# Filler TensorE transposes at phase boundaries of the four-phase layer kernel, with reordered start-up credits in the query phase

A Trainium2 kernel in raw Bass, reviewed for correctness before it was run.

## The reference

~~~python
import numpy as np
import jax
import jax.numpy as jnp
def _softmax(x, axis=-1):
    return jax.nn.softmax(x, axis=axis)
def _gelu(x):
    return jax.nn.gelu(x, approximate=True)
def _silu(x):
    return jax.nn.silu(x)
def _sigmoid(x):
    return jax.nn.sigmoid(x)
def _layernorm(x, axis=-1, eps=1e-05):
    m = jnp.mean(x, axis=axis, keepdims=True)
    v = jnp.var(x, axis=axis, keepdims=True)
    return (x - m) / jnp.sqrt(v + eps)
def _scatter_add(tgt, idx, src, axis=0):
    return tgt.at[idx].add(src)
def _segment_sum(src, seg, n):
    return jax.ops.segment_sum(src, seg, n)
kernel_name = 'mk_flamingo_gated_d2_seqx_r4_39e561'
def setup_inputs(seed: int=0):
    np.random.seed(seed)
    _w = jnp.asarray
    def _rec_inputs():
        import jax
        import jax.numpy as jnp
        _rk = jax.random.key(seed)
        x = 7.22e-05 + 1 * jax.random.normal(jax.random.fold_in(_rk, 1), (16, 112, 512), jnp.float32)
        _lenS = 112 - jax.random.randint(jax.random.fold_in(_rk, 7), (16,), 0, max(1, 112 // 4) + 1, jnp.int32)
        _lenS2 = 375 - jax.random.randint(jax.random.fold_in(_rk, 8), (16,), 0, max(1, 375 // 4) + 1, jnp.int32)
        _ctx_2048P = jax.random.normal(jax.random.fold_in(_rk, 11), (16, 16, 512), jnp.float32)
        _ctx_2048c = jax.random.dirichlet(jax.random.fold_in(_rk, 511), 0.3 * jnp.ones((16,), jnp.float32), (16, 375))
        _ctx_2048t = jnp.einsum('bsk,bkd->bsd', _ctx_2048c, _ctx_2048P)
        _ctx_2048t = _ctx_2048t * jax.lax.rsqrt(jnp.mean(jnp.square(_ctx_2048t)) + 1e-12) * 0.953939
        ctx_2048 = 4.13588e-05 + 0.999923 * (_ctx_2048t + 0.3 * jax.random.normal(jax.random.fold_in(_rk, 611), (16, 375, 512), jnp.float32))
        _g = jax.random.normal(jax.random.fold_in(_rk, 9001), (2, 2), jnp.float32)
        _g = jnp.sign(_g) * jnp.maximum(jnp.abs(_g), 1.0) + (_g == 0) * 1.0
        g_xattn = _g[0]
        g_ffn = _g[1]
        return (x, ctx_2048, g_xattn, g_ffn)
    x, ctx_2048, g_xattn, g_ffn = _rec_inputs()
    def _L0_xattn_setup():
        import math
        import jax, jax.numpy as jnp
        import numpy as np
        HEADS = 16
        MASKED_BIAS = -10000.0
        def _mha(q, k, v):
            B, Sq, D = q.shape
            Sk = k.shape[-2]
            hd = D // HEADS
            qh = q.reshape(B, Sq, HEADS, hd).transpose(0, 2, 1, 3)
            kh = k.reshape(B, Sk, HEADS, hd).transpose(0, 2, 1, 3)
            vh = v.reshape(B, Sk, HEADS, hd).transpose(0, 2, 1, 3)
            scores = jnp.einsum('bhqd,bhkd->bhqk', qh, kh) / math.sqrt(hd)
            qi = jnp.arange(Sq)[:, None] + (Sk - Sq)
            ki = jnp.arange(Sk)[None, :]
            causal = ki <= qi
            scores = jnp.where(causal[None, None], scores, jnp.asarray(MASKED_BIAS, scores.dtype))
            attn = jax.nn.softmax(scores, axis=-1)
            out = jnp.einsum('bhqk,bhkd->bhqd', attn, vh)
            return out.transpose(0, 2, 1, 3).reshape(B, Sq, D)
        key = jax.random.key(seed)
        kq, kk, kv = jax.random.split(key, 3)
        B, S, D = (4, 256, 512)
        q = jax.random.normal(kq, (B, S, D), dtype=jnp.float32)
        k = jax.random.normal(kk, (B, S, D), dtype=jnp.float32)
        v = jax.random.normal(kv, (B, S, D), dtype=jnp.float32)
        return {'q': q, 'k': k, 'v': v}
    _L0_xattn_all = _L0_xattn_setup()
    _L0_xattn_in = {k: v for k, v in _L0_xattn_all.items() if k in ()}
    del _L0_xattn_all
    def _L0_ffn_setup():
        import jax, jax.numpy as jnp
        import numpy as np
        HIDDEN = 512
        INTER = 2048
        SCALE = 64.0
        def fwht(x):
            orig_shape = x.shape
            n = orig_shape[-1]
            x = x.reshape(-1, n)
            h = 1
            while h < n:
                x = x.reshape(-1, n // (2 * h), 2, h)
                a, b = (x[:, :, 0, :], x[:, :, 1, :])
                x = jnp.stack([a + b, a - b], axis=2).reshape(-1, n)
                h *= 2
            return (x / jnp.sqrt(jnp.asarray(n, x.dtype))).reshape(orig_shape)
        key = jax.random.key(seed)
        ks = jax.random.split(key, 8)
        inp = jax.random.normal(ks[0], (4, 512, HIDDEN), dtype=jnp.float32)
        SU_ug = jnp.where(jax.random.bernoulli(ks[1], 0.5, (HIDDEN,)), 1.0, -1.0).astype(jnp.float32)
        SU_dp = jnp.where(jax.random.bernoulli(ks[2], 0.5, (INTER,)), 1.0, -1.0).astype(jnp.float32)
        Wscale_ug = jax.random.uniform(ks[3], (2 * INTER,), jnp.float32, 0.5, 1.5)
        Wscale_dp = jax.random.uniform(ks[4], (HIDDEN,), jnp.float32, 0.5, 1.5)
        W_up = jax.random.normal(ks[5], (INTER, HIDDEN), dtype=jnp.float32) * 0.02
        W_gate = jax.random.normal(ks[6], (INTER, HIDDEN), dtype=jnp.float32) * 0.02
        W_down = jax.random.normal(ks[7], (HIDDEN, INTER), dtype=jnp.float32) * 0.02
        return {'input': inp, 'SU_ug': SU_ug, 'SU_dp': SU_dp, 'Wscale_ug': Wscale_ug, 'Wscale_dp': Wscale_dp, 'W_up': W_up, 'W_gate': W_gate, 'W_down': W_down}
    _L0_ffn_all = _L0_ffn_setup()
    _L0_ffn_in = {k: v for k, v in _L0_ffn_all.items() if k in ('SU_ug', 'SU_dp', 'Wscale_ug', 'Wscale_dp', 'W_up', 'W_gate', 'W_down')}
    del _L0_ffn_all
    def _L1_xattn_setup():
        import jax, jax.numpy as jnp
        import numpy as np
        HIDDEN = 512
        N_HEADS = 16
        N_KV_HEADS = 4
        HEAD_DIM = 128
        EPS = 1e-06
        def rms_norm(x, w, eps=EPS):
            xf = x.astype(jnp.float32)
            var = jnp.mean(xf * xf, axis=-1, keepdims=True)
            return w * (xf * jax.lax.rsqrt(var + eps)).astype(x.dtype)
        key = jax.random.key(seed)
        ks = jax.random.split(key, 8)
        B, S, S_ENC = (4, 512, 256)
        inner = N_HEADS * HEAD_DIM
        kv_dim = N_KV_HEADS * HEAD_DIM
        s = 0.02
        return {'hidden_states': jax.random.normal(ks[0], (B, S, HIDDEN), jnp.float32), 'encoder_hidden_states': jax.random.normal(ks[1], (B, S_ENC, HIDDEN), jnp.float32), 'Wq': jax.random.normal(ks[2], (HIDDEN, inner), jnp.float32) * s, 'Wk': jax.random.normal(ks[3], (HIDDEN, kv_dim), jnp.float32) * s, 'Wv': jax.random.normal(ks[4], (HIDDEN, kv_dim), jnp.float32) * s, 'Wo': jax.random.normal(ks[5], (inner, HIDDEN), jnp.float32) * s, 'q_norm_w': jnp.ones((HEAD_DIM,), jnp.float32), 'k_norm_w': jnp.ones((HEAD_DIM,), jnp.float32)}
    _L1_xattn_all = _L1_xattn_setup()
    _L1_xattn_in = {k: v for k, v in _L1_xattn_all.items() if k in ('Wq', 'Wk', 'Wv', 'Wo', 'q_norm_w', 'k_norm_w')}
    del _L1_xattn_all
    def _L1_ffn_setup():
        import jax, jax.numpy as jnp
        import numpy as np
        N_HEAD = 16
        N_EMBD = 512
        R = 8
        HEAD_DIM = N_EMBD // N_HEAD
        D_STD = HEAD_DIM - R
        THRESHOLD = 0.1
        B, T = (4, 256)
        key = jax.random.key(seed)
        k1, k2, k3, k4, k5 = jax.random.split(key, 5)
        fused_dim = 2 * N_HEAD * D_STD + N_EMBD + 2 * N_HEAD * R
        x = jax.random.normal(k1, (B, T, N_EMBD), dtype=jnp.float32)
        Wa = jax.random.normal(k2, (N_EMBD, fused_dim), dtype=jnp.float32) * 0.02
        Wp = jax.random.normal(k3, (N_EMBD, N_EMBD), dtype=jnp.float32) * 0.02
        w_std = jax.random.uniform(k4, (N_HEAD,), dtype=jnp.float32, minval=0.3, maxval=0.7)
        w_rec = jax.random.uniform(k5, (N_HEAD,), dtype=jnp.float32)
        return {'x': x, 'Wa': Wa, 'Wp': Wp, 'w_std': w_std, 'w_rec': w_rec}
    _L1_ffn_all = _L1_ffn_setup()
    _L1_ffn_in = {k: v for k, v in _L1_ffn_all.items() if k in ('Wa', 'Wp', 'w_std', 'w_rec')}
    del _L1_ffn_all
    return {'x': x, 'ctx_2048': ctx_2048, 'g_xattn': g_xattn, 'g_ffn': g_ffn, 'L0_ffn_SU_ug': _L0_ffn_in['SU_ug'], 'L0_ffn_SU_dp': _L0_ffn_in['SU_dp'], 'L0_ffn_Wscale_ug': _L0_ffn_in['Wscale_ug'], 'L0_ffn_Wscale_dp': _L0_ffn_in['Wscale_dp'], 'L0_ffn_W_up': _L0_ffn_in['W_up'], 'L0_ffn_W_gate': _L0_ffn_in['W_gate'], 'L0_ffn_W_down': _L0_ffn_in['W_down'], 'L1_xattn_Wq': _L1_xattn_in['Wq'], 'L1_xattn_Wk': _L1_xattn_in['Wk'], 'L1_xattn_Wv': _L1_xattn_in['Wv'], 'L1_xattn_Wo': _L1_xattn_in['Wo'], 'L1_xattn_q_norm_w': _L1_xattn_in['q_norm_w'], 'L1_xattn_k_norm_w': _L1_xattn_in['k_norm_w'], 'L1_ffn_Wa': _L1_ffn_in['Wa'], 'L1_ffn_Wp': _L1_ffn_in['Wp'], 'L1_ffn_w_std': _L1_ffn_in['w_std'], 'L1_ffn_w_rec': _L1_ffn_in['w_rec']}
def reference(x, ctx_2048, g_xattn, g_ffn, L0_ffn_SU_ug, L0_ffn_SU_dp, L0_ffn_Wscale_ug, L0_ffn_Wscale_dp, L0_ffn_W_up, L0_ffn_W_gate, L0_ffn_W_down, L1_xattn_Wq, L1_xattn_Wk, L1_xattn_Wv, L1_xattn_Wo, L1_xattn_q_norm_w, L1_xattn_k_norm_w, L1_ffn_Wa, L1_ffn_Wp, L1_ffn_w_std, L1_ffn_w_rec):
    import jax
    import jax.numpy as jnp
    def _L0_xattn_ref(q, k, v):
        import math
        import jax, jax.numpy as jnp
        import numpy as np
        HEADS = 16
        MASKED_BIAS = -10000.0
        def _mha(q, k, v):
            B, Sq, D = q.shape
            Sk = k.shape[-2]
            hd = D // HEADS
            qh = q.reshape(B, Sq, HEADS, hd).transpose(0, 2, 1, 3)
            kh = k.reshape(B, Sk, HEADS, hd).transpose(0, 2, 1, 3)
            vh = v.reshape(B, Sk, HEADS, hd).transpose(0, 2, 1, 3)
            scores = jnp.einsum('bhqd,bhkd->bhqk', qh, kh) / math.sqrt(hd)
            qi = jnp.arange(Sq)[:, None] + (Sk - Sq)
            ki = jnp.arange(Sk)[None, :]
            causal = ki <= qi
            scores = jnp.where(causal[None, None], scores, jnp.asarray(MASKED_BIAS, scores.dtype))
            attn = jax.nn.softmax(scores, axis=-1)
            out = jnp.einsum('bhqk,bhkd->bhqd', attn, vh)
            return out.transpose(0, 2, 1, 3).reshape(B, Sq, D)
        return _mha(q, k, v)
    def _L0_ffn_ref(input, SU_ug, SU_dp, Wscale_ug, Wscale_dp, W_up, W_gate, W_down):
        import jax, jax.numpy as jnp
        import numpy as np
        HIDDEN = 512
        INTER = 2048
        SCALE = 64.0
        def fwht(x):
            orig_shape = x.shape
            n = orig_shape[-1]
            x = x.reshape(-1, n)
            h = 1
            while h < n:
                x = x.reshape(-1, n // (2 * h), 2, h)
                a, b = (x[:, :, 0, :], x[:, :, 1, :])
                x = jnp.stack([a + b, a - b], axis=2).reshape(-1, n)
                h *= 2
            return (x / jnp.sqrt(jnp.asarray(n, x.dtype))).reshape(orig_shape)
        n = SU_ug.shape[0]
        x = input.reshape(-1, n)
        x = fwht(x * SU_ug) / SCALE
        x_up = x @ W_up.T * (Wscale_ug[:INTER] * SCALE)
        x_gate = x @ W_gate.T * (Wscale_ug[INTER:] * SCALE)
        x = jax.nn.silu(x_gate) * x_up
        x = fwht(x * SU_dp) / SCALE
        x = x @ W_down.T * (Wscale_dp * SCALE)
        return x.reshape(input.shape)
    def _L1_xattn_ref(hidden_states, encoder_hidden_states, Wq, Wk, Wv, Wo, q_norm_w, k_norm_w):
        import jax, jax.numpy as jnp
        import numpy as np
        HIDDEN = 512
        N_HEADS = 16
        N_KV_HEADS = 4
        HEAD_DIM = 128
        EPS = 1e-06
        def rms_norm(x, w, eps=EPS):
            xf = x.astype(jnp.float32)
            var = jnp.mean(xf * xf, axis=-1, keepdims=True)
            return w * (xf * jax.lax.rsqrt(var + eps)).astype(x.dtype)
        B, S, _ = hidden_states.shape
        S_enc = encoder_hidden_states.shape[1]
        groups = N_HEADS // N_KV_HEADS
        scale = 1.0 / HEAD_DIM ** 0.5
        q = (hidden_states @ Wq).reshape(B, S, N_HEADS, HEAD_DIM)
        k = (encoder_hidden_states @ Wk).reshape(B, S_enc, N_KV_HEADS, HEAD_DIM)
        v = (encoder_hidden_states @ Wv).reshape(B, S_enc, N_KV_HEADS, HEAD_DIM)
        q = rms_norm(q, q_norm_w)
        k = rms_norm(k, k_norm_w)
        k = jnp.repeat(k, groups, axis=2)
        v = jnp.repeat(v, groups, axis=2)
        scores = jnp.einsum('bqhd,bkhd->bhqk', q, k) * scale
        probs = jax.nn.softmax(scores, axis=-1)
        out = jnp.einsum('bhqk,bkhd->bqhd', probs, v)
        out = out.reshape(B, S, N_HEADS * HEAD_DIM)
        return out @ Wo
    def _L1_ffn_ref(x, Wa, Wp, w_std, w_rec):
        import jax, jax.numpy as jnp
        import numpy as np
        N_HEAD = 16
        N_EMBD = 512
        R = 8
        HEAD_DIM = N_EMBD // N_HEAD
        D_STD = HEAD_DIM - R
        THRESHOLD = 0.1
        B, T = (4, 256)
        Bx, Tx, C = x.shape
        H, D, Ds, r = (N_HEAD, HEAD_DIM, D_STD, R)
        s_std = jnp.sqrt(jnp.clip(w_std, 1e-08, None))
        s_rec = jnp.sqrt(jnp.clip(w_rec, 1e-08, None))
        col_scale = jnp.concatenate([jnp.repeat(s_std, Ds), jnp.repeat(s_std, Ds), jnp.ones((C,), dtype=x.dtype), jnp.repeat(s_rec, r), jnp.repeat(s_rec, r)])
        Wb = Wa * col_scale[None, :]
        fused = x @ Wb
        q_std_end = H * Ds
        k_std_end = q_std_end + H * Ds
        v_end = k_std_end + C
        q_low_end = v_end + H * r
        def heads(t, d):
            return t.reshape(Bx, Tx, H, d).transpose(0, 2, 1, 3)
        Q_std = heads(fused[..., :q_std_end], Ds)
        K_std = heads(fused[..., q_std_end:k_std_end], Ds)
        V = heads(fused[..., k_std_end:v_end], D)
        Q_low = heads(fused[..., v_end:q_low_end], r)
        K_low = heads(fused[..., q_low_end:], r)
        use_ra = (w_rec > THRESHOLD)[None, :, None, None]
        q_tail = jnp.where(use_ra, K_low, Q_low)
        k_tail = jnp.where(use_ra, Q_low, K_low)
        Qf = jnp.concatenate([Q_std, q_tail], axis=-1)
        Kf = jnp.concatenate([K_std, k_tail], axis=-1)
        scale = 1.0 / jnp.sqrt(jnp.asarray(D, dtype=x.dtype))
        scores = jnp.einsum('bhtd,bhsd->bhts', Qf, Kf) * scale
        causal = jnp.tril(jnp.ones((Tx, Tx), dtype=bool))
        scores = jnp.where(causal[None, None], scores, jnp.finfo(scores.dtype).min)
        attn = jax.nn.softmax(scores, axis=-1)
        out = jnp.einsum('bhts,bhsd->bhtd', attn, V)
        y = out.transpose(0, 2, 1, 3).reshape(Bx, Tx, C)
        return y @ Wp
    x = x + jnp.tanh(g_xattn[0]) * _L0_xattn_ref(_layernorm(x, axis=-1), ctx_2048, ctx_2048)
    x = x + jnp.tanh(g_ffn[0]) * _L0_ffn_ref(_layernorm(x, axis=-1), L0_ffn_SU_ug, L0_ffn_SU_dp, L0_ffn_Wscale_ug, L0_ffn_Wscale_dp, L0_ffn_W_up, L0_ffn_W_gate, L0_ffn_W_down)
    x = x + jnp.tanh(g_xattn[1]) * _L1_xattn_ref(_layernorm(x, axis=-1), ctx_2048, L1_xattn_Wq, L1_xattn_Wk, L1_xattn_Wv, L1_xattn_Wo, L1_xattn_q_norm_w, L1_xattn_k_norm_w)
    x = x + jnp.tanh(g_ffn[1]) * _L1_ffn_ref(_layernorm(x, axis=-1), L1_ffn_Wa, L1_ffn_Wp, L1_ffn_w_std, L1_ffn_w_rec)
    return x
_drawn_inputs = setup_inputs
def setup_inputs(seed=0):
    import zlib
    import numpy as np
    out = dict(_drawn_inputs(seed))
    spreads = {'g_ffn': (-1.0, 0.6), 'L1_xattn_q_norm_w': (1.0, 0.6), 'L1_xattn_k_norm_w': (1.0, 0.6)}
    factors = {'L0_ffn_Wscale_dp': 2.948, 'L1_ffn_w_std': 64.0, 'L1_ffn_w_rec': 58.397}
    for name, (base, spread) in spreads.items():
        noise = np.random.default_rng([zlib.crc32(name.encode()), seed]).standard_normal(out[name].shape)
        drawn = base * np.exp(spread * noise) if base else spread * noise
        out[name] = jnp.asarray(drawn.astype(out[name].dtype))
    for name, factor in factors.items():
        out[name] = (out[name] * factor).astype(out[name].dtype)
    return out
~~~

## The kernel before

This version passed the check below.

Parts that the change does not touch are left out, as marked.

~~~python
from contextlib import ExitStack
import concourse.bass as bass
from concourse import mybir
F32 = mybir.dt.float32
F32R = mybir.dt.float32r
U8 = mybir.dt.uint8
ALU = mybir.AluOpType
ACT = mybir.ActivationFunctionType
AX = mybir.AxisListType
B, S, T, D = 16, 112, 375, 512
P = 128
DC = D // P
H = 16
HD = D // H
G = 4
HPG = H // G
KC, KP = 3, T // 3
TE = T + 1
XHD = 128
INTER = 2048
R = 8
DS = HD - R
LN_EPS = 1e-5
RMS_EPS = 1e-6
PASSES = ((0, 0), (0, 1), (1, 0))
def f32(ap):
    return ap.bitcast(F32)
class Memory:
    def __init__(self, nc, phase, side="left"):
        self.nc, self.phase, self.side, self.stack = nc, phase, side, ExitStack()
    def __enter__(self):
        self.semaphores = []
        self.stack.__enter__()
        return self
    def __exit__(self, *what):
        done = self.stack.__exit__(*what)
        if self.semaphores:
            self.nc.clear_and_free_semaphores(self.semaphores)
            self.nc.all_engine_barrier()
        return done
    def sb(self, name, shape, dt=F32):
        return self.stack.enter_context(self.nc.sbuf_tensor(f"{self.phase}_{name}", shape, dt, side=self.side))
    def ps(self, name, shape, dt=F32):
        return self.stack.enter_context(self.nc.psum_tensor(f"{self.phase}_{name}", shape, dt))
    def sem(self, name):
        self.semaphores.append(self.nc.alloc_semaphore(f"{self.phase}_{name}"))
        return self.semaphores[-1]
    def block(self):
        return self.stack.enter_context(self.nc.Block())
def batches(eng, head, body, count=B):
    head((0, 0, 0))
    body(None, (0, 0, 0), (1, 1, 0))
    with eng.Fori(0, count // 2 - 1) as i:
        body((2 * i, 0, i), (2 * i + 1, 1, i), (2 * i + 2, 0, i + 1))
        body((2 * i + 1, 1, i), (2 * i + 2, 0, i + 1), (2 * i + 3, 1, i + 1))
    last = count // 2 - 1
    body((count - 2, 0, last), (count - 1, 1, last), None)
    body((count - 1, 1, last), None, None)
def constants(m):
    return {
        "ident": m.sb("ident", [P, P]),
        "hadamard": m.sb("hadamard", [P, P]),
        "neghalf": m.sb("neghalf", [P, H]),
        "rms_eps": m.sb("rms_eps", [P, G]),
        "ln_eps": m.sb("ln_eps", [P, 1]),
        "later": m.sb("later", [S, S], U8),
        "gates": m.sb("gates", [P, 4]),
        "qk_w": m.sb("qk_w", [P, 1]),
        "bn": m.sb("bn", [S, B, 6]),
        "mv": m.sb("mv", [S, B, 2]),
        "ve": m.sb("ve", [S, B]),
        "rstd": m.sb("rstd", [S, B, 1]),
    }
STAGE_V = KC * D
RAW = 2
WEIGHTS = ("q0", "k0", "q1", "k1", "q2", "k2", "q3", "k3", "v", "p")
CTX = 3
# ... lines 78 to 100 left out
def phase_a(nc, keep, io, ab):
    PAIRS = H // 2
    FINAL = PAIRS - 1
    STAGES = IC.bit_length() - 1
    DOWN_OPS = 2 * STAGES
    RING = 4
# ... lines 107 to 109 left out
    with Memory(nc, "a") as m:
# ... lines 111 to 152 left out
        HADAMARD_STAGES = P.bit_length() - 1
# ... lines 154 to 204 left out
        def _(sp):
# ... lines 206 to 216 left out
            def load_x(b):
                if b:
                    sp.wait_ge(xn_done, b)
                sp.dma_start(xin[:, :], io["x"][b, :, :]).then_inc(x_loaded, 16)
            def load_residual(b):
# ... lines 222 to 283 left out
            sp.dma_start(ab["down_scale"][:, :], row.broadcast_to([P, D])).then_inc(ab["scales_loaded"], 16)
            sp.wait_ge(w_split, 4)
            load_down(0)
            def load_lead(c):
# ... lines 288 to 331 left out
        def _(pool):
            pool.memset(keep["ident"][:, :], 0.0).then_inc(zeroed, 1)
            pool.memset(ones[:, :], 1.0).then_inc(zeroed, 1)
            pool.memset(keep["neghalf"][:, :], -0.5).then_inc(zeroed, 1)
# ... lines 336 to 345 left out
            def deviations(b):
                pool.wait_ge(x_moments, b + 1)
                pool.tensor_tensor(x_ve[:, :], x_mv[:, 1:2], keep["ln_eps"][0:S, :], ALU.add).then_inc(x_shifted, 1)
                pool.wait_ge(x_shifted, b + 1)
# ... lines 350 to 553 left out
        def _(dve):
# ... lines 555 to 587 left out
            def sum_keys(b, c):
                dve.wait_ge(squared, KC * b + c + 1)
                dve.tensor_reduce(ssq[:, :], squares[:, :].rearrange("p (g d) -> p g d", g=G), axis=AX.X, op=ALU.add).then_inc(ssq_done, 1)
            def scale_keys(b, c):
                dve.wait_ge(rk_done, KC * b + c + 1)
# ... lines 593 to 640 left out
            moments(0)
            dve.wait_ge(x_scaled, 1)
            dve.tensor_scalar(xn[:, :], xin[:, :], x_mv[:, 0:1], x_rstd[:, :], ALU.subtract, ALU.mult).then_inc(xn_done, 1)
            dve.wait_ge(later_set, 1)
            for c in range(KC):
# ... lines 646 to 707 left out
        def _(pe):
# ... lines 709 to 746 left out
            def turn_queries(b):
                pe.wait_ge(xn_done, b + 1)
                free_out("queries", b, 0)
                for n in range(DC):
# ... lines 751 to 766 left out
            def project(b, what, c, half):
                bank, ready = (keys, k_ready) if what == "k" else (values, v_ready)
                cols = slice(0, D) if what == "k" else slice(D, 2 * D)
                if half == 0:
                    if what == "v" and c == 2 and b >= 2:
                        pe.wait_ge(xr_split, b - 1)
                    if b == 0 and c == 0 and what == "v":
                        pe.wait_ge(w_split, 4)
                    if what == "k":
                        pe.wait_ge(kn_done, KC * b + c + 1)
# ... lines 777 to 784 left out
                for n, (s, r, k) in enumerate(passes):
                    if n // 6 == half:
                        if early and n in (0, 4):
                            pe.wait_ge(w_hi, 2 if n else 1)
                        if early and n in (8, 10):
                            pe.wait_ge(w_split, 2 if n == 10 else 1)
                        last = pe.matmul(bank[0:KP, :], kT[s][:, b % 2, k, c * KP:(c + 1) * KP], w[r][:, k, cols],
                                         start=n == 0, stop=n == len(passes) - 1)
# ... lines 793 to 860 left out
            scores(0, 0)
            project(0, "k", 0, 0)
            for b in range(B + 1):
                cur, before, after = b < B, 0 < b <= B, b + 1 < B
                for n in range(PAIRS):
                    if n % 2 == 0:
                        if cur and n + 2 < PAIRS:
                            scores(b, n // 2 + 1)
                        elif after:
                            scores(b + 1, 0)
                    if cur:
                        turn_probs(b, n, 0)
                    if n == 0 and before:
                        weigh(b - 1, G - 1)
                    if n == 0 and b == B:
                        pe.wait_ge(ab["scales_loaded"], 48)
                        pe.transpose(turned[:, 0:3 * IC], scale_rows[:, :], ident[0:3 * IC, 0:3 * IC]).then_inc(scales_turned, 1)
                    if n in (2, 4, 6) and cur:
                        weigh(b, n // 2 - 1)
                    if n == 0 and after:
                        turn_ctx(b + 1, 0)
                    if n == 1 and before:
                        turn_back(b - 1)
                    if n == 1 and cur:
                        project(b, "k", 0, 1)
                    if n == 3 and after:
                        turn_ctx(b + 1, 2)
                    if n == 3 and cur:
                        project(b, "k", 1, 0)
                    if n == 5 and cur:
                        project(b, "v", 1, 1)
                    if n == 5 and b >= 2 and cur:
                        turn_z(b - 2)
                    if n == 6 and b >= 2 and cur:
                        rotate_z(b - 2)
                    if n == 7 and cur:
                        project(b, "v", 2, 0)
                    if cur:
                        turn_probs(b, n, 1)
                    if n == 2 and cur:
                        project(b, "v", 0, 1)
                    if n == 4 and cur:
                        project(b, "v", 1, 0)
                    if n == 6 and cur:
                        project(b, "k", 2, 1)
# ... lines 906 to 928 left out
IC = INTER // P
NG = 4
BPG = B // NG
GS = BPG * S
def phase_b(nc, keep, io, ab, bq):
    TILES = (4, 4, 2, 4)
    LEAD = 2
    LATE = 4
    ORDER = {7: 0, 9: 1, 11: 2, 13: 3}
    NORMAL = 3 * IC + 4
    SPLIT = {3 * IC + 7: 0, 3 * IC + 8: 1, 3 * IC + 9: 2, 3 * IC + 10: 3}
    THRESHOLD = 0.1
    CLIP = 1e-8
    QS, KS, QL, KL = 0, H * DS, 2 * H * DS + D, 2 * H * DS + D + H * R
    WIDTH = KL + H * R
    final = B - 1
    GROUPS = len(TILES)
    WIDE = 4 * P
    STEPS = IC * GROUPS
# ... lines 948 to 952 left out
    with Memory(nc, "b") as m:
# ... lines 954 to 1110 left out
        def _(act):
# ... lines 1112 to 1119 left out
            for t in range(STEPS):
                g, c, p, width = place(t)
                if t == LATE + 1:
                    act.wait_ge(z_turned, 1)
                    act.activation(zT[:, :], gate[LATE % 2][:, 0:DC * S], ACT.Copy).then_inc(z_copied, 1)
                act.wait_ge(gu_ready, t + 1)
                act.activation(silu[:, p, 0:width], gate[p][:, 0:width], ACT.Silu, scale=ug_scale[:, IC + c:IC + c + 1]).then_inc(silu_done, 1)
                if g == 0:
                    act.wait_ge(down_scaled, c + 1)
# ... lines 1129 to 1267 left out
                pe.wait_ge(h_done, LATE + 1)
                for c in range(DC):
                    last = pe.transpose(gate[LATE % 2][:, c * S:(c + 1) * S], z[:, 0, c * P:(c + 1) * P], keep["ident"][0:S, 0:S])
                last.then_inc(z_turned, 1)
            def rotate_late():
                pe.wait_ge(z_copied, 1)
                pe.matmul(up[LATE % 2][:, 0:DC * S], keep["hadamard"][:, :], zT[:, :], start=True, stop=True).then_inc(z_rotated, 1)
            for c in range(DC):
                last = pe.transpose(y[3][:, c * S:(c + 1) * S], z[:, 0, c * P:(c + 1) * P], keep["ident"][0:S, 0:S])
            last.then_inc(early_turned, 1)
            project(0)
            pe.wait_ge(early_copied, 1)
            pe.matmul(y[2][:, 0:DC * S], keep["hadamard"][:, :], zT[:, :], start=True, stop=True).then_inc(early_rotated, 1)
            for t in range(1, STEPS):
                project(t)
                if t == LATE + 1:
                    turn_late()
                reduce(t - 1)
                if t == LATE + 1:
                    rotate_late()
            reduce(STEPS - 1)
def phase_c_queries(nc, keep, io, wo, bq, qd):
    TILES = B * S // P
    LAG = 2
    QW = G * D
    SPLIT_WO = 2
    FIRST_LO = [s for s, r in PASSES].index(1)
    WEIGHTS_AT = ((1, 2), (3,), (), ())
    TURN_X = 1
    with Memory(nc, "q") as m:
        w_raw = bq["raw"][:, :].rearrange("p (c n) -> p c n", c=DC)
        w = [m.sb(f"w_{n}", [P, DC, QW - D], F32R) for n in ("hi", "lo")]
        xT = [m.sb(f"xT_{n}", [P, 2, DC, P], F32R) for n in ("hi", "lo")]
        qT = m.sb("qT", [P, 2, H, P])
        xin = bq["xin"]
        x_bn, x_mv = m.sb("x_bn", [P, 2, 6]), m.sb("x_mv", [P, 2, 2])
        x_ve, x_rstd = m.sb("x_ve", [P, 2]), m.sb("x_rstd", [P, 2])
        xn = bq["xn"]
        squares = qd["squares"]
        ssq = m.sb("ssq", [P, 2, G])
        ssq_eps = m.sb("ssq_eps", [P, 2, G])
        rq = m.sb("rq", [P, 2, G])
        qn = qd["qn"]
# ... lines 1311 to 1327 left out
        def _(sp):
# ... lines 1329 to 1332 left out
            def body(before, cur, after):
                if after:
                    if before:
                        sp.wait_ge(xn_done, before[0] + 1)
                    load_x(*after)
                if cur and not before:
                    sp.wait_ge(w_split, G)
                wo_heads = io["Wo"].rearrange("(h p) n -> p h n", p=P)
                if cur:
                    if before:
                        sp.wait_ge(wo_split, before[0] + 1)
                    sp.dma_start(wo_raw[:, cur[0], :], wo_heads[:, cur[0], :]).then_inc(wo_loaded[cur[1]], 16)
                if cur and not after:
# ... lines 1346 to 1357 left out
        def _(pool):
            def deviations(b, p, half):
                pool.wait_ge(x_moments, b + 1)
                pool.tensor_tensor(x_ve[:, p:p + 1], x_mv[:, p, 1:2], keep["ln_eps"][:, :], ALU.add).then_inc(x_shifted, 1)
                pool.wait_ge(x_shifted, b + 1)
                pool.tensor_tensor(x_rstd[:, p:p + 1], x_ve[:, p:p + 1], keep["neghalf"][:, 0:1], ALU.pow).then_inc(x_scaled, 1)
            def body(before, cur, after):
                if after:
                    deviations(*after)
                for n in range(G if cur else 0):
                    t = G * cur[0] + n + 1
                    pool.wait_ge(ssq_done, t + 1)
                    pool.tensor_tensor(ssq_eps[:, n % 2, :], ssq[:, n % 2, :], keep["rms_eps"][:, :], ALU.add).then_inc(eps_done, 1)
                    pool.wait_ge(eps_done, t)
# ... lines 1372 to 1374 left out
        def _(act):
# ... lines 1376 to 1390 left out
            def body(before, cur, after):
                for n in range(G):
                    if cur and not before:
                        for part in WEIGHTS_AT[n]:
                            weights_hi(part)
                    if cur:
                        act.wait_ge(q_ready, G * cur[0] + n + 1)
                        act.wait_ge(ssq_done, G * cur[0] + n + 1)
                        act.activation(squares[:, :], q_bank[n][:, :], ACT.Square, scale=float(XHD) ** -0.5).then_inc(squared, 1)
                    if n == (SPLIT_WO if cur else 0) and before:
                        h, p, half = before
                        act.wait_ge(wo_loaded[p], 16 * half + 16)
                        act.activation(wo[0][:, h, :], wo_raw[:, h, :], ACT.Copy).then_inc(wo_hi, 1)
                        if not cur:
                            act.wait_ge(wo_rest_loaded, 16)
                            act.activation(wo[0][:, TILES:H, :], wo_raw[:, TILES:H, :], ACT.Copy).then_inc(wo_hi, 1)
                    late = cur if n >= LAG else before
                    if late:
                        copy_queries(*late, (n - LAG) % G)
                    if n == TURN_X and after:
                        head(after)
            batches(act, head, body, TILES)
        @block.vector
        def _(dve):
            for signal, credit in ((qn_done, G), (x_split, 1), (ssq_done, 1), (wo_split, 1), (w_split, 1)):
                dve.sem_inc(signal, credit)
            for signal in (x_counted, x_moments, x_shifted, x_scaled, xn_done):
                dve.sem_inc(signal, 1)
            dve.sem_inc(x_loaded[0], 16)
            for n in range(2):
                dve.sem_inc(q_stored[n], 16)
            def moments(b, p, half):
                dve.wait_ge(x_loaded[p], 16 * half + 16)
                dve.bn_stats(x_bn[:, p, :], xin[:, p, :]).then_inc(x_counted, 1)
                tile = b + 1
                if not isinstance(tile, int):
                    tile = dve.to_reg(tile)
                    dve.wait_ge(w_loaded[0], 16)
                dve.wait_ge(x_counted, tile)
                dve.bn_aggr(x_mv[:, p, :], x_bn[:, p, :]).then_inc(x_moments, 1)
            def normalize(b, p, half):
                dve.wait_ge(x_scaled, b + 1)
                dve.tensor_scalar(xn[:, :], xin[:, p, :], x_mv[:, p, 0:1], x_rstd[:, p:p + 1],
                                  ALU.subtract, ALU.mult).then_inc(xn_done, 1)
            def x_lo(b, p, half):
                dve.wait_ge(x_hi, b + 1)
                dve.tensor_tensor(xT[1][:, p, :, :], x_bank[:, 0:DC * P].rearrange("p (c s) -> p c s", c=DC),
                                  f32(xT[0][:, p, :, :]), ALU.subtract).then_inc(x_split, 1)
            def head(cur):
                x_lo(*cur)
            def weights_lo(n):
                dve.wait_ge(w_hi, n + 1)
                dve.tensor_tensor(weights(1, n), w_raw[:, :, n * D:(n + 1) * D], f32(weights(0, n)), ALU.subtract).then_inc(w_split, 1)
            def sum_squares(b, n):
                t = G * b + n + 1
                dve.wait_ge(squared, t)
                dve.tensor_reduce(ssq[:, n % 2, :], squares[:, :].rearrange("p (h d) -> p h d", h=G), axis=AX.X, op=ALU.add).then_inc(ssq_done, 1)
            def scale(b, n):
                t = G * b + n + 1
                dve.wait_ge(rq_done, t)
                dve.wait_ge(q_turned, t)
                dve.tensor_tensor(qn[:, n % 2, :].rearrange("p (h d) -> p h d", h=G), q_bank[n][:, :].rearrange("p (h d) -> p h d", h=G),
                                  rq[:, n % 2, :].unsqueeze(2).broadcast_to([P, G, XHD]), ALU.mult).then_inc(qn_done, 1)
            def body(before, cur, after):
                for n in range(G):
# ... lines 1456 to 1470 left out
                    if n == (SPLIT_WO if cur else 0) and before:
                        h = before[0]
                        dve.wait_ge(wo_hi, h + 1)
                        dve.tensor_tensor(wo[1][:, h, :], wo_raw[:, h, :], f32(wo[0][:, h, :]), ALU.subtract).then_inc(wo_split, 1)
                        if not cur:
                            dve.wait_ge(wo_hi, TILES + 1)
                            dve.tensor_tensor(wo[1][:, TILES:H, :], wo_raw[:, TILES:H, :], f32(wo[0][:, TILES:H, :]), ALU.subtract).then_inc(wo_split, 1)
                    if n == TURN_X and after:
                        x_lo(*after)
            batches(dve, head, body, TILES)
        @block.tensor
        def _(pe):
            pe.sem_inc(q_turned, 2)
            ident = keep["ident"]
            def head(cur):
                b = cur[0]
                pe.wait_ge(xn_done, b + 1)
                pe.wait_ge(x_split, b + 1)
                for c in range(DC):
                    last = pe.transpose(x_bank[:, c * P:(c + 1) * P], xn[:, c * P:(c + 1) * P], ident[:, :])
                last.then_inc(x_turned, 1)
            def project(b, p, n):
                if n == 0:
                    pe.wait_ge(x_hi, b + 1)
                pe.wait_ge(qn_done, G * b + n + 1)
                for k, (s, r) in enumerate(PASSES):
                    if n == 0 and k == FIRST_LO:
                        pe.wait_ge(x_split, b + 1 + 1)
                    for c in range(DC):
                        last = pe.matmul(q_bank[n][:, :], xT[s][:, p, c, :], weights(r, n)[:, c, :],
                                         start=k == 0 and c == 0, stop=k == len(PASSES) - 1 and c == DC - 1)
                last.then_inc(q_ready, 1)
            def turn(b, n):
                t = G * b + n + 1
                pe.wait_ge(qn_done, t + G)
                pe.wait_ge(q_copied, t)
                for h in range(G):
                    last = pe.transpose(t_bank[n % 2][:, h * P:(h + 1) * P], qn[:, n % 2, h * P:(h + 1) * P], ident[:, :])
                last.then_inc(q_turned, 1)
            def body(before, cur, after):
                for n in range(G):
                    if cur and not before:
                        pe.wait_ge(w_split, n + 1)
                    if cur:
                        project(cur[0], cur[1], n)
                    late = cur if n >= LAG else before
                    if late:
                        turn(late[0], (n - LAG) % G)
                    if n == TURN_X and after:
                        head(after)
            batches(pe, head, body, TILES)
def phase_c_attention(nc, keep, io, wo, qd, cd):
    HEADS = B * H
    GROUPS = B * G
    SLOTS = HEADS // 2
    AHEAD, RING = 4, 4
    LAG = 6
    TOKENS = 3 * P
    TILES = B * S // P
    SPREAD = (5, 4, 5, 4, 5, 4, 5) + (G,) * (TILES // 2)
    def tile_at(s):
        first = G
        for i, n in enumerate(SPREAD):
            if n + first > s >= first:
                return i, range(H * (s - first) // n, H * (s - first + 1) // n)
            first += n
            first = max(first, G * ((P * (i + 2) - 1) // S))
        return None, ()
    def pieces(b):
        first = b * S % TOKENS
# ... lines 1541 to 1545 left out
    with Memory(nc, "c") as m:
# ... lines 1547 to 1575 left out
        def _(sp):
# ... lines 1577 to 1592 left out
            def store(i):
                sp.wait_ge(x_done, i + 1)
                sp.dma_start(by_tiles(io["x3"])[i, :, :], xout[:, i % 2, :]).then_inc(x_stored[i % 2], 16)
                if i == TILES - 1:
                    return
# ... lines 1598 to 1625 left out
        def _(pool):
# ... lines 1627 to 1633 left out
            def deviations(i):
                pool.wait_ge(x_moments, i + 1)
                pool.tensor_tensor(x_ve[:, i % 2:i % 2 + 1], x_mv[:, i % 2, 1:2], keep["ln_eps"][:, :], ALU.add).then_inc(x_shifted, 1)
                pool.wait_ge(x_shifted, i + 1)
                pool.tensor_tensor(x_rstd[:, i % 2:i % 2 + 1], x_ve[:, i % 2:i % 2 + 1], keep["neghalf"][:, 0:1], ALU.pow).then_inc(x_scaled, 1)
            def queries_lo(t):
                pool.wait_ge(q_hi, t + 1)
# ... lines 1641 to 1662 left out
        def _(act):
# ... lines 1664 to 1678 left out
            def exps(n):
                act.wait_ge(max_done, n + 1)
                if n >= AHEAD:
                    act.wait_ge(turned_ready, n - AHEAD + 1)
                c = n % (2 * H)
                act.activation(probs[:, n % AHEAD, :], score[n % AHEAD][0:S, 0:T], ACT.Exp, bias=nmax[:, c:c + 1],
# ... lines 1685 to 1730 left out
        def _(dve):
# ... lines 1732 to 1737 left out
            def maximum(n):
                c = n % (2 * H)
                dve.wait_ge(scores_ready, n + 1)
                dve.tensor_reduce(nmax[:, c:c + 1], score[n % AHEAD][0:S, 0:T], axis=AX.X, op=ALU.max, negate=True).then_inc(max_done, 1)
            def reciprocals(n):
                c = n % (2 * H)
# ... lines 1744 to 1765 left out
            def moments(i):
                dve.wait_ge(x_done, i + 1)
                dve.bn_stats(x_bn[:, i % 2, :], xout[:, i % 2, :]).then_inc(x_counted, 1)
                dve.wait_ge(x_counted, i + 1)
                dve.bn_aggr(x_mv[:, i % 2, :], x_bn[:, i % 2, :]).then_inc(x_moments, 1)
            def normalize(i):
                dve.wait_ge(x_scaled, i + 1)
                if i >= 2:
                    dve.wait_ge(n_stored[i % 2], 16 * (i // 2))
# ... lines 1775 to 1803 left out
        def _(pe):
            ident = keep["ident"]
            def scores(n):
# ... lines 1807 to 1810 left out
                if n >= AHEAD:
                    pe.wait_ge(probs_ready, n - AHEAD + 1)
                for i, (s, r) in enumerate(PASSES):
                    if j == 0 and s + r:
# ... lines 1815 to 1826 left out
                pe.wait_ge(pT_split, HPG * t + HPG)
                pe.wait_ge(v_split, t + 1)
                if t:
                    pe.wait_ge(o_split, t)
                for n, (s, r) in enumerate(PASSES):
                    for c in range(KC):
                        last = pe.matmul(outp[:, 0:HPG * S], v[s][:, t % RING, c, :], pT[r][:, t % 2, c, :, :].rearrange("p j s -> p (j s)"),
                                         start=n == 0 and c == 0, stop=n == len(PASSES) - 1 and c == KC - 1)
                last.then_inc(out_ready, 1)
            def project(s):
                i, heads = tile_at(s)
                for h in heads:
                    place = slice(i * P % TOKENS, i * P % TOKENS + P)
                    t = G * ((P * (i + 1) - 1) // S) + h // HPG
                    pe.wait_ge(o_split, t + 1)
                    if h == 0 and i:
                        pe.wait_ge(x_done, i)
                    for n, (s, r) in enumerate(PASSES):
                        last = pe.matmul(y[:, :], oT[s][:, h, place], wo[r][:, h, :], start=h == 0 and n == 0,
                                         stop=h == H - 1 and n == len(PASSES) - 1)
                    last.then_inc(projected, 1)
            for n in range(AHEAD):
                scores(n)
            for u in range(SLOTS + 5):
                for n in (2 * u, 2 * u + 1):
                    if n < HEADS:
                        turn(n)
                for n in (2 * u + AHEAD, 2 * u + AHEAD + 1):
                    if n < HEADS:
                        scores(n)
                if u % 2 and 3 <= u < SLOTS + 3:
                    weigh((u - 3) // 2)
                if u % 2 == 0 and u >= LAG:
                    project((u - LAG) // 2)
def phase_d(nc, keep, io, qd, cd):
    SETS, RING, V_RING = 2, 4, 5
    QUADS = B * G
    SLOTS = QUADS // 2
    SPAN = SLOTS // NG
    V0 = 2 * H * DS
    LOWEST = -3.4028234663852886e38
    SPARE = 256
    scale = float(HD) ** -0.5
    weights = WEIGHTS
    FIRST_BLOCKS = "x0 x1 x2 x3 q0 k0 q1 k1 q2 k2 q3 k3"
    SCORES_AFTER = "q2"
    START = {0: "v0 v1", 1: "v2 v3"}
    SECOND_TURNED = {0: "x0 x1", 1: "x2 x3"}
    TURNED = {-2: "x0", -1: "x1", 0: "x2", 1: "x3"}
    LATER = {2: "q0", 3: "k0 q1", 4: "k1", 5: "q2 k2", 6: "q3", 7: "k3 v0", 8: "v1", 9: "v2 v3"}
    LAST = {2: "q0", 3: "k0 q1", 4: "k1", 5: "q2 k2", 6: "q3", 7: "k3", 8: "v0", 10: "v1", 12: "v2", 14: "v3"}
    LATE = 11
    WP_PARTS = 2
    def blocks(u):
        found = [(0, name) for name in START.get(u, "").split()]
        for g in range(1, NG):
# ... lines 1883 to 1893 left out
    FIRST = len(first_blocks)
# ... lines 1895 to 1900 left out
    with Memory(nc, "f") as m:
# ... lines 1902 to 1933 left out
        block = m.block()
        def bank(g, name):
            n = uses.index((g, name))
            return (*work, turned, outp)[n % 4] if n < FIRST else work[n % 2]
# ... lines 1938 to 1945 left out
        def _(sp):
            def load_normal(b):
                if b >= BPG:
                    sp.wait_ge(work_ready, number(b // BPG - 1, "x3"))
                sp.dma_start(xn[b % BPG], io["xn3"][b, :, :]).then_inc(xn_loaded[b % BPG], 16)
            def load_weight(name):
                if name == "v":
                    sp.dma_start(wide_raw[:, :, :], io["Wa"].rearrange("(c p) n -> p c n", p=P)[:, :, V0:V0 + D]).then_inc(w_loaded[name], 16)
                elif name == "p":
                    sp.wait_ge(w_split, weights.index("v") + 1)
                    sp.dma_start(wide_raw[:, :, :], io["Wp"].rearrange("(c p) n -> p c n", p=P)).then_inc(w_loaded[name], 16)
                else:
                    if int(name[1]) >= 2:
                        sp.wait_ge(w_split, weights.index(name[0] + str(int(name[1]) - 2)) + 1)
                    sp.dma_start(raw_of(name), io["wa"][int(name[1]) + (G if name[0] == "k" else 0), :, :, :]).then_inc(w_loaded[name], 16)
            def load_residual(b):
                if b >= 2:
                    sp.wait_ge(x_done, b - 1)
                sp.dma_start(xin[:, b % 2, :], io["x3"][b, :, :]).then_inc(xin_loaded[b % 2], 16)
            def store(b):
                sp.wait_ge(x_done, b + 1)
# ... lines 1967 to 1991 left out
        def _(pool):
            for t in range(QUADS):
# ... lines 1994 to 1997 left out
                if t == 1:
                    pool.wait_ge(x_moments, 1)
                    pool.tensor_tensor(x_ve[:, :], x_mv[:, 1:2], keep["ln_eps"][:, :], ALU.add).then_inc(x_shifted, 1)
                    pool.wait_ge(x_shifted, 1)
                    pool.tensor_tensor(x_rstd[:, :], x_ve[:, :], keep["neghalf"][:, 0:1], ALU.pow).then_inc(x_scaled, 1)
        @block.scalar
        def _(act):
# ... lines 2005 to 2073 left out
        def _(dve):
            dve.memset(score[0:S, :, SPARE:SPARE + S], LOWEST).then_inc(lowest_set, 1)
            dve.wait_ge(lowest_set, 1)
            def output_weights_lo(n):
# ... lines 2078 to 2080 left out
            def weights_lo(name):
                dve.wait_ge(w_hi, weights.index(name) + 1)
                if name == "v":
                    dve.tensor_tensor(w[1][:, :, 2 * D:], wide_raw[:, :, :], f32(w[0][:, :, 2 * D:]), ALU.subtract).then_inc(w_split, 1)
                else:
                    dve.tensor_tensor(w[1][:, :, weight_of(name)], raw_of(name), f32(w[0][:, :, weight_of(name)]), ALU.subtract).then_inc(w_split, 1)
            def item_lo(g, name):
                if name[0] == "v":
# ... lines 2089 to 2147 left out
            weights_lo("v")
            dve.bn_stats(x_bn[:, :], tile_out).then_inc(x_counted, 1)
            dve.wait_ge(x_counted, 1)
            dve.bn_aggr(x_mv[:, :], x_bn[:, :]).then_inc(x_moments, 1)
            for u in range(SLOTS + 3):
                for b in finished(u - 1):
# ... lines 2154 to 2174 left out
                if u == 0:
                    dve.wait_ge(x_scaled, 1)
                    dve.tensor_scalar(tile_norm, tile_out, x_mv[:, 0:1], x_rstd[:, 0:1], ALU.subtract, ALU.mult).then_inc(n_done, 1)
        @block.tensor
        def _(pe):
# ... lines 2180 to 2192 left out
            def run_item(g, name):
                out, n = bank(g, name), int(name[1])
                free_bank(g, name)
                if name[0] == "x":
# ... lines 2197 to 2200 left out
                    return
                pe.wait_ge(work_hi, number(g, "x3"))
                if g == 0:
                    pe.wait_ge(w_split, weights.index("v" if name[0] == "v" else name) + 1)
                for m_, (s, r) in enumerate(PASSES):
                    if m_ == 1:
                        pe.wait_ge(work_lo, split_number(g, "x3"))
                    for c in range(DC):
                        flags = dict(start=m_ == 0 and c == 0, stop=m_ == len(PASSES) - 1 and c == DC - 1)
# ... lines 2210 to 2214 left out
            def scores(t, half):
                b, i = divmod(t, G)
                g, j = divmod(b, BPG)
                if half == 0:
                    if t == 0:
                        pe.wait_ge(lowest_set, 1)
                    if t >= SETS:
                        pe.wait_ge(probs_ready, t - SETS + 1)
                    pe.wait_ge(work_lo, max(split_number(g, f"q{i}"), split_number(g, f"k{i}")))
                else:
# ... lines 2225 to 2252 left out
                    h = HPG * i + n
                    last = pe.matmul(outp[rows(n), i * S:(i + 1) * S], v[:, b % V_RING, h * HD:(h + 1) * HD], pT[:, t % 2, n, :],
                                     start=True, stop=True)
                if i == G - 1:
                    last.then_inc(out_ready, 1)
            def project(b):
                pe.wait_ge(o_split, b + 1)
                free_bank(b, "y")
                if b == 0:
                    pe.wait_ge(wp_split, WP_PARTS)
                for n, (s, r) in enumerate(PASSES):
                    for c in range(DC):
                        last = pe.matmul(bank(b, "y")[0:S, :], oT[s][:, c, :], wp[r][:, c, :], start=n == 0 and c == 0,
                                         stop=n == len(PASSES) - 1 and c == DC - 1)
                last.then_inc(y_ready, 1)
            def next_scores(u):
                for half in range(2):
                    for t in (2 * u, 2 * u + 1):
                        scores(t, half)
            for g, name in first_blocks:
                run_item(g, name)
                if name == SCORES_AFTER:
                    next_scores(0)
            for u in range(SLOTS + 2):
                if u + 1 < SLOTS:
                    next_scores(u + 1)
                if 0 < u <= SLOTS:
                    weigh(2 * u - 2)
                    weigh(2 * u - 1)
                if u < SLOTS:
                    turn(2 * u)
                for g, name in blocks(u)[:1]:
                    run_item(g, name)
                for b in finished(u):
                    if not blocks(u):
                        project(b)
                if u < SLOTS:
                    turn(2 * u + 1)
                for g, name in blocks(u)[1:]:
                    run_item(g, name)
                for b in finished(u):
                    if blocks(u):
                        project(b)
                for g, name in turns(u):
                    run_item(g, name)
def flamingo_layers(nc, ins, out):
    io = dict(ins, out=out)
    for name in ("x1", "x2", "x3"):
        io[name] = nc.dram_tensor(name, [B, S, D], F32).ap()
    io["xn3"] = nc.dram_tensor("xn3", [B, S, D], F32).ap()
    io["k1"] = nc.dram_tensor("k1", [B, P, G, TE], F32).ap()
    io["v1"] = nc.dram_tensor("v1", [B, KP, KC, D], F32).ap()
    io["wug"] = nc.dram_tensor("wug", [IC, P, 2, D], F32).ap()
    io["wdn"] = nc.dram_tensor("wdn", [IC, P, D], F32).ap()
    io["xt"] = nc.dram_tensor("xt", [2, P, DC, B * S], F32).ap()
    io["q1"] = nc.dram_tensor("q1", [P, H, B * S], F32).ap()
    io["wa"] = nc.dram_tensor("wa", [2 * G, P, DC, P], F32).ap()
# ... lines 2310 to 2350 left out
_INS = {"x": "x", "ctx": "ctx_2048", "g_xattn": "g_xattn", "g_ffn": "g_ffn"}
# ... lines 2352 to 2356 left out
def kernel(**inputs):
# ... lines 2358 to 2363 left out
    for short, name in _INS.items():
        a = _np.ascontiguousarray(inputs[name])
        arrays[f"in_{name}_dram"] = a
        ins[short] = nc.dram_tensor(f"in_{name}_dram", a.shape, _mybir.dt.from_np(a.dtype), kind="ExternalInput").ap()
    out = nc.dram_tensor("out_0_dram", (B, S, D), F32, kind="ExternalOutput").ap()
# ... lines 2369 to 2372 left out
~~~

## The change

The TensorE clock falls back when the array sits idle at the seams between phases, so the next burst of matmuls starts at half rate. A helper, `keep_busy`, issues throw-away transposes of the identity into a PSUM bank that holds nothing live, at the tail or head of each phase where TensorE would otherwise wait. In the query phase the vector engine's start-up credits are also reordered, so that those TensorE waits on first are granted first. No result depends on the filler output.

~~~diff
--- before.py
+++ after.py
@@ -46,8 +46,11 @@
         self.semaphores.append(self.nc.alloc_semaphore(f"{self.phase}_{name}"))
         return self.semaphores[-1]
     def block(self):
         return self.stack.enter_context(self.nc.Block())
+def keep_busy(pe, keep, bank, count):
+    for _ in range(count):
+        pe.transpose(bank, keep["ident"][:, :], keep["ident"][:, :])
 def batches(eng, head, body, count=B):
     head((0, 0, 0))
     body(None, (0, 0, 0), (1, 1, 0))
     with eng.Fori(0, count // 2 - 1) as i:
@@ -878,10 +881,14 @@
                     if n in (2, 4, 6) and cur:
                         weigh(b, n // 2 - 1)
                     if n == 0 and after:
                         turn_ctx(b + 1, 0)
+                    if n == 1 and b == B:
+                        keep_busy(pe, keep, keys[:, 0:P], 8)
                     if n == 1 and before:
                         turn_back(b - 1)
+                    if n == 1 and b == B:
+                        keep_busy(pe, keep, keys[:, 0:P], 6)
                     if n == 1 and cur:
                         project(b, "k", 0, 1)
                     if n == 3 and after:
                         turn_ctx(b + 1, 2)
@@ -1285,8 +1292,9 @@
                 reduce(t - 1)
                 if t == LATE + 1:
                     rotate_late()
             reduce(STEPS - 1)
+            keep_busy(pe, keep, gate[(STEPS - 1) % 2][:, 0:P], 9)
 def phase_c_queries(nc, keep, io, wo, bq, qd):
     TILES = B * S // P
     LAG = 2
     QW = G * D
@@ -1411,11 +1419,11 @@
                         head(after)
             batches(act, head, body, TILES)
         @block.vector
         def _(dve):
-            for signal, credit in ((qn_done, G), (x_split, 1), (ssq_done, 1), (wo_split, 1), (w_split, 1)):
+            for signal, credit in ((xn_done, 1), (x_split, 1), (qn_done, G), (w_split, 1), (ssq_done, 1), (wo_split, 1)):
                 dve.sem_inc(signal, credit)
-            for signal in (x_counted, x_moments, x_shifted, x_scaled, xn_done):
+            for signal in (x_counted, x_moments, x_shifted, x_scaled):
                 dve.sem_inc(signal, 1)
             dve.sem_inc(x_loaded[0], 16)
             for n in range(2):
                 dve.sem_inc(q_stored[n], 16)
@@ -1509,14 +1517,20 @@
                 last.then_inc(q_turned, 1)
             def body(before, cur, after):
                 for n in range(G):
                     if cur and not before:
+                        if n == 0:
+                            keep_busy(pe, keep, q_bank[G - 1][:, 0:P], 5)
                         pe.wait_ge(w_split, n + 1)
                     if cur:
                         project(cur[0], cur[1], n)
+                    if n == 1 and not cur:
+                        keep_busy(pe, keep, q_bank[0][:, 0:P], 20)
                     late = cur if n >= LAG else before
                     if late:
                         turn(late[0], (n - LAG) % G)
+                    if n == 1 and not cur:
+                        keep_busy(pe, keep, q_bank[0][:, 0:P], 8)
                     if n == TURN_X and after:
                         head(after)
             batches(pe, head, body, TILES)
 def phase_c_attention(nc, keep, io, wo, qd, cd):
@@ -1844,8 +1858,9 @@
                     for n, (s, r) in enumerate(PASSES):
                         last = pe.matmul(y[:, :], oT[s][:, h, place], wo[r][:, h, :], start=h == 0 and n == 0,
                                          stop=h == H - 1 and n == len(PASSES) - 1)
                     last.then_inc(projected, 1)
+            keep_busy(pe, keep, score[AHEAD - 1][:, 0:P], 9)
             for n in range(AHEAD):
                 scores(n)
             for u in range(SLOTS + 5):
                 for n in (2 * u, 2 * u + 1):
@@ -1857,8 +1872,9 @@
                 if u % 2 and 3 <= u < SLOTS + 3:
                     weigh((u - 3) // 2)
                 if u % 2 == 0 and u >= LAG:
                     project((u - LAG) // 2)
+            keep_busy(pe, keep, score[0][:, 0:P], 7)
 def phase_d(nc, keep, io, qd, cd):
     SETS, RING, V_RING = 2, 4, 5
     QUADS = B * G
     SLOTS = QUADS // 2
@@ -2270,8 +2286,10 @@
                     for t in (2 * u, 2 * u + 1):
                         scores(t, half)
             for g, name in first_blocks:
                 run_item(g, name)
+                if name == "x3":
+                    keep_busy(pe, keep, score[:, 2 * SETS - 1, 0:P], 6)
                 if name == SCORES_AFTER:
                     next_scores(0)
             for u in range(SLOTS + 2):
                 if u + 1 < SLOTS:
~~~

## The check

The check is the build for the chip, then a run in the instruction-level simulator with its race detector on. The run must end, and the outputs must be finite and agree with the reference within bounds. The ways it can end:

A. it passes
B. a data race: two accesses to the same memory (SBUF, PSUM or DRAM) that nothing orders, a PSUM bank conflict among them
C. a semaphore race: a wait that different increments can meet, or an increment or clear that is not ordered with a wait and can change what the wait sees
D. deadlock or hang: instructions wait on each other for ever, whether the build finds the cycle, the simulator stops, or the run times out
E. NaN or inf turns up in an output or on the way
F. wrong values: finite, but they differ from the reference by more than the check allows
G. a read of memory that was never written or still holds another tile's data, or an access out of bounds
H. the build refuses the kernel: no space, an operand or instruction that the hardware rules do not allow, or a check of the builder such as low-precision accumulation
I. the chip stops the program with an error

## The review, before the run

The filler adds no increments, so no semaphore total changes. Every filler write goes to PSUM without a wait of its own. The question at each site is therefore who else touches that bank, and what earlier TensorE wait orders it.

**Credits.** `xn_done` moves from the second `sem_inc` loop into the first and still gets 1. The other signals keep G, 1, 1, 1, 1. All come from the same engine as the later increments. Safe.

**Query phase, start.** `q_bank[G - 1]` is written before `project(0, 0, 3)`, its first real use. No engine has read it yet in this phase. Safe.

**Query phase, tail.** `not cur` holds only in the last static body, with before = 13.
- `q_bank[0]` was last read by the Square and by `scale(13, 0)`.
- `turn(13, 0)` already waited `qn_done >= 53 + 4`. With the credit of 4, that means 53 real scales, the last being `scale(13, 0)`.
- The Square precedes that scale through `squared`, `ssq_done` and `rq_done`. Safe.

**Phase b tail.** STEPS = 64, so the bank is `gate[1]`. Its reader is the Silu of step 63. `reduce(63)` needs h of step 63, which needs that Silu. Safe on the visible pattern.

**Attention, head and tail.** `score[3]` is unused before `scores(3)`, and the phase barrier precedes it. `score[0]` last held head 252. The maximum and exp of head 252 must finish before `turn(252)`. Safe.

**Phase a, b == B.** `keys` last held chunk 2 of batch 15. `project` frees this bank with `pe.wait_ge(kn_done, KC * b + c + 1)`, and the filler has no such wait. It relies on an earlier wait, such as that of the transpose of the last normalised keys, covering `scale_keys(15, 2)`. Those lines are not shown. Plausible but open.

**Phase d, after x3.** This site deserves the least trust. The filler writes `score[:, 2 * SETS - 1, 0:P]`: bank 3, columns 0–127, all 128 partitions. The vector engine's first instruction is `dve.memset(score[0:S, :, SPARE:SPARE + S], LOWEST)`. It writes columns 256–367 of every score bank, bank 3 included, on partitions 0–111. The bytes are disjoint, but the bank and quadrants are the same.

The only TensorE wait on that memset is `pe.wait_ge(lowest_set, 1)`, inside `scores` at t == 0, half 0. `next_scores(0)` runs only after `SCORES_AFTER = "q2"`. The filler runs after x3, five items earlier in `FIRST_BLOCKS`.

Other paths that could order the two:
- x0 to x3 take four different banks, `(*work, turned, outp)`, as first users, so `free_bank` should have nothing to wait for.
- Their inputs come by `load_next`, issued in the attention phase, before this memset.
- The first wait on split work, `work_hi`, comes at q0, after the filler.

So no chain visible runs from the vector engine's memset to these six transposes. In practice the memset may end first, but that is timing and not ordering.

Heads occupy 2 × 112 = 224 columns per bank, apparently below SPARE = 256. The existing `lowest_set` wait therefore guards a shared bank, not shared bytes. The Trainium skill's PSUM page says that a TensorE write and a VectorE write in one bank and quadrant collide even at disjoint columns, and that the guard must be per bank and quadrant.

**Shapes and dtypes.** Each output is a 128×128 fp32 slice of one bank, and the source is the fp32 identity set in phase a. `keys` is indexed `[0:KP, :]`, which suggests 128 partitions. No accumulation group is open in any target bank. Repeated TensorE writes to one place are in program order.

**Numerics.** Nothing reads filler values. Columns 0–127 of score bank 3 are rewritten by real scores before any read.

If the detector compares only bytes, or only actual overlap in time, the phase d site would slip through.

A 0.36, B 0.56, C 0.01, D 0.01, E 0.01, F 0.02, G 0.01, H 0.01, I 0.01

Forecast: B.

## The result

The version failed with a data race.

~~~text
PsumBankConflict: PSUM bank conflict (core 0): PE WRITE(f_score) and the earlier DVE WRITE(f_score) both use PSUM bank 3, partitions 0-31, and nothing orders them: the earlier instruction is DVE instruction #1984 and engine PE is only synchronized with DVE instructions through #1983. Two engines may not access one 2048-byte PSUM bank within the same 32-partition quadrant at the same time, reads included and whether or not their bytes overlap (here partitions 0-111 on DVE and 0-127 on PE): the bank is one single-ported RAM per partition and the hardware does not arbitrate. On trn2 the NEFF runs to completion and NRT reports TRAINIUM_NC_ERROR_TYPE_PSUM_COLLISION (NRT_EXEC_COMPLETED_WITH_ERR, code 1004), a colliding read can return corrupted data and a colliding Activation or DVE write is mostly dropped; measured for every pairing of a PE write, an Activation read or write and a DVE read or write in one block, clean across quadrants and across banks. Order the two with a semaphore wait, or put them on different banks. (neuron-cc's scheduler fences such pairs, in a pass concourse does not run; Tile serializes the accesses to each PSUM bank.)
Prior Instruction I-25197 : DVE Memset out=[dt.float32@f_score_set+256:[[2048, 112], [512, 4], [1, 112]]] mode=Const constant=4286578687  update:S[f_lowest_set]++1
Current Instruction I-25962 :  PE Matmult out=[dt.float32@f_score_set+1536:[[2048, 128], [1, 128]]] in=[dt.float32@keep_ident_set:[[128, 128], [1, 128]], dt.float32@keep_ident_set:[[128, 128], [1, 128]]] start_tensor_calc=True stop_tensor_calc=True is_transpose=True tile_size=(128, 128) tile_position=(0, 0) 
~~~

## The repair

A later version passed the same check. Against the failing version:

~~~diff
--- before.py
+++ after.py
@@ -1867,19 +1867,18 @@
                     if n < HEADS:
                         turn(n)
                 for n in (2 * u + AHEAD, 2 * u + AHEAD + 1):
                     if n < HEADS:
                         scores(n)
                 if u % 2 and 3 <= u < SLOTS + 3:
                     weigh((u - 3) // 2)
                 if u % 2 == 0 and u >= LAG:
                     project((u - LAG) // 2)
-            keep_busy(pe, keep, score[0][:, 0:P], 7)
 def phase_d(nc, keep, io, qd, cd):
     SETS, RING, V_RING = 2, 4, 5
     QUADS = B * G
     SLOTS = QUADS // 2
     SPAN = SLOTS // NG
     V0 = 2 * H * DS
     LOWEST = -3.4028234663852886e38
     SPARE = 256
     scale = float(HD) ** -0.5
@@ -2281,20 +2280,18 @@
                         last = pe.matmul(bank(b, "y")[0:S, :], oT[s][:, c, :], wp[r][:, c, :], start=n == 0 and c == 0,
                                          stop=n == len(PASSES) - 1 and c == DC - 1)
                 last.then_inc(y_ready, 1)
             def next_scores(u):
                 for half in range(2):
                     for t in (2 * u, 2 * u + 1):
                         scores(t, half)
             for g, name in first_blocks:
                 run_item(g, name)
-                if name == "x3":
-                    keep_busy(pe, keep, score[:, 2 * SETS - 1, 0:P], 6)
                 if name == SCORES_AFTER:
                     next_scores(0)
             for u in range(SLOTS + 2):
                 if u + 1 < SLOTS:
                     next_scores(u + 1)
                 if 0 < u <= SLOTS:
                     weigh(2 * u - 2)
                     weigh(2 * u - 1)
                 if u < SLOTS:
~~~

## Which parts matter

Each of these was run through the same check:

- only the part of the repair at lines 1876 to 1876 (from `keep_busy(pe, keep, score[0][:, 0:P], 7)`) of the failing version: failed with a data race, as before
- only the part of the repair at lines 2290 to 2291 (from `if name == "x3":`) of the failing version: passed the check

## Why

The fault is the filler in phase d: `if name == "x3":` followed by `keep_busy(pe, keep, score[:, 2 * SETS - 1, 0:P], 6)`. With SETS = 2 it writes score bank 3.

**The two accesses.** The earlier one is the vector engine's first instruction in the phase, `dve.memset(score[0:S, :, SPARE:SPARE + S], LOWEST).then_inc(lowest_set, 1)`.
- The tool prints its output as `f_score_set+256:[[2048, 112], [512, 4], [1, 112]]`. That is 112 partitions and four blocks of 112 elements, 512 apart.
- The fourth block starts at 256 + 3 × 512 = 1792, which is column 256 of bank 3.
- The transpose writes from `f_score_set+1536`, and 3 × 512 = 1536 is column 0 of the same bank. It covers 128 columns on 128 partitions.

The columns, 0–127 and 256–367, do not meet. The bank and the quadrants do, and the message applies its rule "whether or not their bytes overlap".

**Why nothing orders them.** TensorE's explicit wait on the memset is `pe.wait_ge(lowest_set, 1)`, inside `scores` under `if half == 0:` and `if t == 0:`. The waits on later vector-engine work that are visible in `run_item`, such as `w_split`, begin at q0, which also comes after the filler. The first call to `scores` comes from `next_scores(0)`, which the loop reaches only when `name == SCORES_AFTER`, that is, after q2. In `FIRST_BLOCKS` q2 is the fifth item after x3, so in code order the filler precedes the wait.

The message agrees: the memset is DVE instruction #1984 and TensorE is "only synchronized with DVE instructions through #1983". TensorE had seen everything up to the memset and not the memset itself. The version before had the same memset and the same wait. Its first TensorE use of a score bank was behind that wait, and it passed.

**The repair.** It deletes two fillers, and the part runs separate them.
- Removing only the phase d filler passed. Those lines are the whole cause of the failure.
- Removing only `keep_busy(pe, keep, score[0][:, 0:P], 7)` at the end of the attention phase failed as before. It has nothing to do with the race, and the run that kept it passed.

Deleting the phase d filler is a real cure: the unordered access no longer exists, and the first TensorE write to a score bank is again behind `lowest_set`. The cost is that the gap after x3 is no longer filled.

A repair that keeps the filler would put `pe.wait_ge(lowest_set, 1)` before it (not run). The increment is on the memset itself, so it marks completion. Choosing another score bank would not help, because the memset touches all four.

The remaining fillers, in phases a and b, in the query phase and at the head of attention, stayed in both passing versions, as did the reordered credits. None of them causes this failure.

**Not settled.** The runs do not show why the attention-tail filler was also dropped, whether any filler gains speed, or how close in time the two instructions came. The message does not say which of the six transposes it stopped on. The first is the likely one, since all six have the same operands.

## On a chip

It could do harm: the Trainium skill's PSUM page says a TensorE write and a VectorE write in one bank and quadrant at the same moment raise PSUM_COLLISION (status 1004) and that the colliding VectorE write is mostly dropped, which here would lose part of the `LOWEST` fill. That needs the two to overlap in time. Nothing in the code prevents it, and no chip run is shown.

## The review in hindsight

The review was right, and it named the exact pair of instructions. The deciding step was to ask who else writes the bank rather than the bytes: it computed the memset's columns 256–367 against the filler's 0–127 and kept going because "the bank and quadrants are the same". It then placed `pe.wait_ge(lowest_set, 1)` in code order, after q2, against a filler after x3.

It held back 0.36 for a pass in case "the detector compares only bytes, or only actual overlap in time". The message answers both: it disregards byte overlap, and it objects because "nothing orders them".

The other open place was the `keys` filler in phase a, whose ordering rests partly on omitted lines. The review marked it "Plausible but open". That filler stayed in the two versions that passed, so it did not cause a failure there.

## What to carry to other kernels

A write whose result nobody reads is still an access to its PSUM bank. When filler work is added or moved, list every other engine's access to that bank and its 32-partition quadrants, at whatever columns, set-up memsets included. For each access that comes before the new write, look for a wait on the writing engine, earlier in code order than that write, that covers the access's completion. For each access that comes after, look for a wait on the other engine that covers the completion of the filler, which carries no increment of its own here. A wait that sits at the bank's old first use does not protect a new, earlier use.
